# A change to a kernel

A Trainium2 kernel in raw Bass. Each change is traced through the code before it is run; then its result is given, and at the end why.

## The inputs

From the reference program:

~~~python
kernel_name = 'mk_gnn_resnorm_d2_gnn_r32_f093d8'
~~~

The reference program's inputs, by name, type and shape:

~~~text
x: float32 [50000, 128]
src: int32 [75000]
dst: int32 [75000]
L0_gnn_Wl0: float32 [128, 128]
L0_gnn_Wr0: float32 [128, 128]
L0_gnn_att0: float32 [128]
L0_gnn_b0: float32 [128]
L0_gnn_Wl1: float32 [128, 128]
L0_gnn_Wr1: float32 [128, 128]
L0_gnn_att1: float32 [128]
L0_gnn_b1: float32 [128]
L0_gnn_Wl2: float32 [128, 128]
L0_gnn_Wr2: float32 [128, 128]
L0_gnn_att2: float32 [128]
L0_gnn_b2: float32 [128]
L1_gnn_W1: float32 [128, 128]
L1_gnn_b1: float32 [128]
L1_gnn_WA: float32 [128, 128]
L1_gnn_WB: float32 [4, 128]
L1_gnn_W2: float32 [128, 256]
L1_gnn_b2: float32 [128]
~~~

## The kernel

This version passes the check below. Parts that the changes do not touch are left out, as marked.

~~~python
import concourse.bass as bass
from concourse import mybir
from contextlib import ExitStack
F32 = mybir.dt.float32
I32 = mybir.dt.int32
ALU = mybir.AluOpType
ACT = mybir.ActivationFunctionType
AX = mybir.AxisListType
P = 128
D = 128
N = 50000
E = 75000
MIX = 4
K = 8
COLS = -(-E // (P * 2 * K)) * 2 * K
CHUNKS = COLS // K
# ... lines 17 to 20 left out
NJ = N // P
KN = 3
NCHUNKS = NJ // KN
# ... lines 24 to 29 stand in the diff
    def __init__(self, eng, sem):
        self.eng, self.sem, self.n = eng, sem, 0
    def link(self, ins):
        self.n += 1
        ins.then_inc(self.sem, 1)
        self.eng.wait_ge(self.sem, self.n)
# ... lines 36 to 41 stand in the diff
        self.eng.sem_inc(self.sem, 1)
        self.eng.wait_ge(self.sem, self.n + 1)
        self.eng.sem_clear(self.sem)
        self.n = 0
def run_bodies(eng, count, body):
    body(0, first=True, last=False)
    with eng.Fori(1, count - 1, 1) as i:
        body(i, first=False, last=False)
    body(count - 1, first=False, last=True)
def build(nc, t, out):
    ctx = ExitStack()
    with ctx:
        def sb(name, shape, dt=F32):
            return ctx.enter_context(nc.sbuf_tensor(name, shape, dt))
        def sem(name):
# ... lines 57 to 63 stand in the diff
        ident = sb("ident", [P, P])
        ones = sb("ones", [P, P])
        wlr = sb("wlr", [P, 3, 2 * D])
# ... lines 67 to 73 left out
        w2t = sb("w2t", [P, 2, D])
        b1_col = sb("b1_col", [P, 1])
# ... lines 76 to 81 stand in the diff
        mult = sb("mult", [P, COLS])
        head = sb("head", [P, COLS])
# ... lines 84 to 89 stand in the diff
        run_max = sb("run_max", [P, COLS + 1])
        run_sum = sb("run_sum", [P, COLS + 1])
        wide = sb("wide", [P, COLS])
        with ExitStack() as scope:
            edge_in = scope.enter_context(nc.sbuf_tensor("edge_in", [P, COLS + 2], I32))
            src_in = scope.enter_context(nc.sbuf_tensor("src_in", [P, COLS], I32))
            w_in = scope.enter_context(nc.sbuf_tensor("w_in", [P, 5 * D], F32))
# ... lines 97 to 107 stand in the diff
            weights_turned = sem("weights_turned")
            diag_made = sem("diag_made")
            nodes_spread = sem("nodes_spread")
            take_made = sem("take_made")
            take_turned = sem("take_turned")
            setup_chain = sem("setup_chain")
# ... lines 114 to 120 stand in the diff
                        sp.dma_start(edge_in[0:FULL, 1:COLS + 1], main).then_inc(edges_in, 16)
                        sp.dma_start(edge_in[FULL:FULL + 1, 1:REST + 1],
                                     dst[FULL * COLS:E].rearrange("(p c) -> p c", p=1)).then_inc(edges_in, 16)
                        sp.dma_start(edge_in[1:FULL + 1, 0:1], main[:, COLS - 1:COLS]).then_inc(edges_in, 16)
                        sp.dma_start(edge_in[0:FULL - 1, COLS + 1:COLS + 2], main[1:FULL, 0:1]).then_inc(edges_in, 16)
                        sp.dma_start(edge_in[FULL - 1:FULL, COLS + 1:COLS + 2],
                                     dst[FULL * COLS:FULL * COLS + 1].rearrange("(p c) -> p c", p=1)).then_inc(edges_in, 16)
                        sp.dma_start(src_in[0:FULL, :],
# ... lines 129 to 134 stand in the diff
                        for l in range(3):
                            act.dma_start(wlr[:, l, 0:D], t[f"L0_gnn_Wl{l}"]).then_inc(weights_in, 16)
                            act.dma_start(wlr[:, l, D:2 * D], t[f"L0_gnn_Wr{l}"]).then_inc(weights_in, 16)
                            act.dma_start(att[:, l, :], t[f"L0_gnn_att{l}"].unsqueeze(0).broadcast_to([P, D])).then_inc(weights_in, 16)
                            act.dma_start(gat_bias[:, l:l + 1], t[f"L0_gnn_b{l}"].unsqueeze(1)).then_inc(weights_in, 16)
                        act.dma_start(b1_col[:, :], t["L1_gnn_b1"].unsqueeze(1)).then_inc(weights_in, 16)
                    act.dma_start(b2_rows[:, :], t["L0_gnn_b2"].unsqueeze(0).broadcast_to([P, D])).then_inc(weights_in, 16)
                    act.dma_start(ob_rows[:, :], t["L1_gnn_b2"].unsqueeze(0).broadcast_to([P, D])).then_inc(weights_in, 16)
# ... lines 143 to 156 left out
                def _(pe):
                    pe.wait_ge(consts_made, 4)
                    pe.wait_ge(weights_in, 16 * 19)
                    for j in range(4):
                        pe.transpose(ps_w[:, j * D:(j + 1) * D], w_in[:, j * D:(j + 1) * D], ident[:, :]).then_inc(weights_turned, 1)
                    pe.transpose(ps_w2[:, 0:MIX], w_in[0:MIX, 4 * D:5 * D], ident[0:MIX, 0:MIX]).then_inc(weights_turned, 1)
                    pe.wait_ge(diag_made, 1)
                    pe.matmul(ps_g[:, 0:P], ones[:, :], diag[:, :], start=True, stop=True).then_inc(nodes_spread, 1)
                    pe.wait_ge(take_made, 1)
                    pe.transpose(ps_g[:, P:2 * P], take[:, :], ident[:, :]).then_inc(take_turned, 1)
                @block.vector
                def _(dve):
# ... lines 169 to 174 stand in the diff
                    chain.mark(dve.tensor_copy(gather_idx[:, 0:COLS], src_in[:, ::-1]))
                    chain.link(dve.tensor_copy(edge_dst[:, :], edge_in[:, ::-1]))
                    here, before, after = edge_dst[:, 1:COLS + 1], edge_dst[:, 0:COLS], edge_dst[:, 2:COLS + 2]
# ... lines 178 to 185 left out
                    chain.link(dve.tensor_scalar(wide[:, :], wide[:, :], -1.0, 1.0, ALU.mult, ALU.add))
                    chain.link(dve.scalar_tensor_tensor(head[:, :], here, first_dst[:, 0:1], wide[:, :], ALU.is_equal, ALU.mult))
                    chain.link(dve.tensor_reduce(small[:, 0:1], head[:, :], AX.X, ALU.add))
# ... lines 189 to 194 stand in the diff
                    dve.wait_ge(consts_made, 4)
                    dve.tensor_scalar(diag[:, :], ident[:, :], first_dst[:, 0:1], None, ALU.mult).then_inc(diag_made, 1)
# ... lines 197 to 207 left out
        tables = [t["x"]] + gat_table
        signals = GatSignals(lambda name: sem(f"gat_{name}"))
        for l in range(3):
# ... lines 211 to 218 stand in the diff
                             dict(ident=ident, b2_rows=b2_rows, w1t=w1t, b1_col=b1_col))
        with ExitStack() as scope:
            mixing_pass(nc, scope, hidden, agg_table,
                        dict(ident=ident, gather_idx=gather_idx, scatter_idx=scatter_idx, cont=cont,
                             head=head, count=count, inv_count=inv_count,
                             fix_idx=fix_idx, take=take, wat=wat, wbt=wbt, wide=wide))
        with ExitStack() as scope:
            node_pass_out(nc, scope, agg_table, hidden, normed, out,
                          dict(ident=ident, ob_rows=ob_rows, w2t=w2t))
def gather(pool, dst, table, idx):
    return pool.indirect_dma_start(dst, None, table[:, :], bass.IndirectOffsetOnAxis(ap=idx, axis=0))
# ... lines 230 to 235 stand in the diff
        self.seed_turned = sem("seed_turned")
        self.seed_evacuated = sem("seed_evacuated")
        self.seed_projected = sem("seed_projected")
        self.idx_staged = sem("idx_staged")
        self.gathered = [sem(f"gathered{s}") for s in range(2)]
        self.turned = sem("turned")
        self.evacuated = sem("evacuated")
        self.projected = sem("projected")
        self.xlr_ready = sem("xlr_ready")
        self.summed = sem("summed")
        self.drop_ready = sem("drop_ready")
        self.grown_ready = sem("grown_ready")
# ... lines 248 to 254 stand in the diff
        self.fix_gathered = sem("fix_gathered")
        self.fix_scattered = sem("fix_scattered")
        self.fix_dve = sem("fix_dve")
        self.fix_pe = sem("fix_pe")
        self.fix_act = sem("fix_act")
def gat_layer(nc, scope, sg, l, table_in, table_out, w, att_rows, bias, c):
    def sb(name, shape, dt=F32):
        return scope.enter_context(nc.sbuf_tensor(f"g{l}_{name}", shape, dt))
    def ps(name):
        return scope.enter_context(nc.psum_tensor(f"g{l}_{name}", [P, 512], F32))
    rows = [sb(f"rows{s}", [P, K, D]) for s in range(2)]
    rows_t = [sb(f"rows_t{h}", [P, 4 * P]) for h in range(2)]
    xlr = [sb(f"xlr{s}", [P, K, 2 * D]) for s in range(2)]
    xr_kept = sb("xr_kept", [P, D])
    mixed = sb("mixed", [P, K, D])
    score = sb("score", [P, K])
# ... lines 271 to 283 stand in the diff
    ps_b = [ps(f"ps_b{j}") for j in range(2)]
    diag = sb("diag", [P, 2 * P])
    share = sb("share", [P, P + 1])
    share_t = sb("share_t", [P, P])
    fixed = sb("fixed", [P, D])
    st = sb("st", [P, 8])
    def activate(act, dst, src):
        if bias is None:
            return act.activation(dst, src, ACT.Copy)
        return act.activation(dst, src, ACT.Relu, bias=bias)
    BODIES = CHUNKS // 2
    DONE, TURNS = l * CHUNKS, l * BODIES
    with nc.Block() as block:
# ... lines 297 to 328 stand in the diff
            pe.transpose(ps_b[0][:, 0:P], rows[1][:, 0, :], c["ident"][:, :]).then_inc(sg.seed_turned, 1)
            pe.wait_ge(sg.seed_evacuated, l + 1)
            pe.matmul(ps_b[0][:, P:2 * P], rows_t[0][:, 0:P], w[:, D:2 * D], start=True, stop=True).then_inc(sg.seed_projected, 1)
            def body(i, first, last):
                for s in range(2):
                    n = i * 2 + s
                    at = n + DONE
                    pe.wait_ge(sg.gathered[s], (i + (TURNS + 1)) * (16 * K))
                    for h in range(2):
                        if not (first and s == 0):
                            pe.wait_ge(sg.evacuated, at * 2 - 1 + h)
                        for k in range(4):
                            ins = pe.transpose(ps_t[h][:, k * P:(k + 1) * P], rows[s][:, 4 * h + k, :], c["ident"][:, :])
                        ins.then_inc(sg.turned, 1)
                    for j in range(4):
# ... lines 344 to 347 left out
                        for k in range(2):
                            kk = (2 * j + k) % 4
                            ins = pe.matmul(ps_x[j][:, k * 2 * D:(k + 1) * 2 * D],
# ... lines 351 to 354 left out
        def _(act):
# ... lines 356 to 370 left out
            def body(i, first, last):
                for s in range(2):
                    n = i * 2 + s
                    at = n + DONE
# ... lines 375 to 381 left out
                    for k in range(K):
                        act.wait_ge(sg.share_ready, at + 1)
                        act.activation(part[:, k, :], xlr[s][:, k, 0:D], ACT.Copy,
                                       scale=new_share[:, k:k + 1]).then_inc(sg.part_ready, 1)
            run_bodies(act, BODIES, body)
        @block.vector
        def _(dve):
# ... lines 389 to 463 stand in the diff
            own_max, own_sum, top, own_share, total, inv = (st[:, j:j + 1] for j in range(6))
            last_max, last_sum = c["run_max"][:, COLS:COLS + 1], c["run_sum"][:, COLS:COLS + 1]
            chain.mark(dve.tensor_scalar(diag[:, 0:P], c["ident"][:, :], last_max, None, ALU.mult))
            chain.settle()
            dve.tensor_scalar(diag[:, P:2 * P], c["ident"][:, :], last_sum, None, ALU.mult).then_inc(sg.fix_dve, 1)
            chain.link(dve.tensor_tensor(c["wide"][:, :], c["run_max"][:, 1:COLS + 1], c["head"][:, :], ALU.mult))
            chain.link(dve.tensor_reduce(own_max, c["wide"][:, :], AX.X, ALU.add))
            chain.link(dve.tensor_tensor(c["wide"][:, :], c["run_sum"][:, 1:COLS + 1], c["head"][:, :], ALU.mult))
            chain.link(dve.tensor_reduce(own_sum, c["wide"][:, :], AX.X, ALU.add))
# ... lines 473 to 500 left out
        def _(pe):
            pe.wait_ge(sg.fix_dve, 5 * l + 1)
            pe.matmul(ps_b[1][:, 0:2 * P], c["ones"][:, :], diag[:, :], start=True, stop=True).then_inc(sg.fix_pe, 1)
# ... lines 504 to 510 stand in the diff
    def chunk(self, lag):
        return self.i * self.unroll + (self.u - lag)
    def slot(self, lag, ring):
        return (self.u - lag) % ring
    def turn(self, lag, ring):
        return self.i * (self.unroll // ring) + (self.u - lag) // ring
    def live(self, lag):
        n = self.chunk(lag)
        return not isinstance(n, int) or 0 <= n < self.total
# ... lines 520 to 538 stand in the diff
def is_tail(n):
    return isinstance(n, int) and n == NCHUNKS
def node_cols(n):
    return 1 if is_tail(n) else KN
def node_rows(table, n, store=False):
# ... lines 544 to 549 left out
class RowNorm:
    def __init__(self, sb, sem, rows, ring):
        self.rows, self.ring = rows, ring
# ... lines 553 to 568 left out
    def squares(self, act, v, lag=0):
# ... lines 570 to 572 left out
        for j in range(k):
            ins = act.activation(self.sq[:, r, j, :], self.rows[r][:, j, :], ACT.Square,
# ... lines 575 to 586 left out
    def normalise(self, dve, chain, v):
        n, r, k = v.chunk(2), v.slot(2, self.ring), node_cols(v.chunk(2))
        dve.wait_ge(self.rstd_ready, n + 1)
        for j in range(k):
            ins = dve.tensor_scalar(self.rows[r][:, j, :], self.rows[r][:, j, :], self.neg_mean[r][:, j:j + 1],
# ... lines 592 to 596 left out
def node_pass_hidden(nc, scope, x, gat_out, normed, hidden, c):
    def sb(name, shape, dt=F32):
        return scope.enter_context(nc.sbuf_tensor(f"nh_{name}", shape, dt))
    def ps(name):
        return scope.enter_context(nc.psum_tensor(f"nh_{name}", [P, 512], F32))
    def sem(name):
        return scope.enter_context(nc.semaphore(f"nh_{name}"))
    R = 8
    L = R
    total = NCHUNKS + 1
# ... lines 607 to 612 left out
    ps_y, ps_h, ps_b = ([ps(f"{name}{s}") for s in range(2)] for name in ("ps_y", "ps_h", "ps_b"))
# ... lines 614 to 617 left out
    turned = sem("turned")
# ... lines 619 to 625 left out
    chain_sem = sem("chain")
# ... lines 627 to 629 left out
            def step(v):
                if v.live(0):
                    n, r, k = v.chunk(0), v.slot(0, L), node_cols(v.chunk(0))
                    wait(sp, added, n - L + 1)
                    sp.dma_start(x_in[r][:, 0:k, :], node_rows(x, n)).then_inc(loaded[r], 16)
                    sp.dma_start(g_in[r][:, 0:k, :], node_rows(gat_out, n)).then_inc(loaded[r], 16)
                if v.live(8):
                    n, r, k = v.chunk(8), v.slot(8, R), node_cols(v.chunk(8))
                    sp.wait_ge(norm.y_ready, n + 1)
                    sp.dma_start(node_rows(normed, n, True), y[r][store_lo(n):P, 0:k, :]).then_inc(stored_y[r], 16)
                if v.live(9):
                    n, r, k = v.chunk(9), v.slot(9, R), node_cols(v.chunk(9))
                    sp.wait_ge(h_ready, n + 1)
                    sp.dma_start(node_rows(hidden, n, True), h[r][store_lo(n):P, 0:k, :]).then_inc(stored_h[r], 16)
# ... lines 644 to 652 left out
            def step(v):
                if v.live(0):
                    n, r, k = v.chunk(0), v.slot(0, L), node_cols(v.chunk(0))
                    pool.wait_ge(loaded[r], (v.turn(0, L) + 1) * 32)
                    pool.tensor_tensor(g_in[r][:, 0:k, :], g_in[r][:, 0:k, :],
                                       c["b2_rows"][:, :].unsqueeze(1).broadcast_to([P, k, D]),
                                       ALU.add).then_inc(biased, 1)
                if v.live(1):
                    norm.rstds(pool, v)
# ... lines 662 to 665 left out
            def step(v):
                if v.live(0):
                    n, r, q, k = v.chunk(0), v.slot(0, R), v.slot(0, L), node_cols(v.chunk(0))
                    dve.wait_ge(biased, n + 2)
                    wait(dve, stored_y[r], v.turn(0, R) * 16)
                    wait(dve, turned, n - R + 1)
                    dve.tensor_tensor(y[r][:, 0:k, :], x_in[q][:, 0:k, :], g_in[q][:, 0:k, :], ALU.add).then_inc(added, 1)
                    dve.wait_ge(added, n + 1)
                    norm.sums(dve, chain, v)
                if v.live(1):
                    norm.variances(dve, v)
                if v.live(2):
                    norm.normalise(dve, chain, v)
# ... lines 679 to 724 left out
def mixing_pass(nc, scope, hidden, agg_table, c):
    def sb(name, shape, dt=F32):
        return scope.enter_context(nc.sbuf_tensor(f"mx_{name}", shape, dt))
    def ps(name):
        return scope.enter_context(nc.psum_tensor(f"mx_{name}", [P, 512], F32))
    def sem(name):
        return scope.enter_context(nc.semaphore(f"mx_{name}"))
    R = 4
    K = KM
    MD = MIX * D
    LATE = 5
    rows = [sb(f"rows{r}", [P, K, D]) for r in range(R)]
    gidx = [sb(f"gidx{r}", [P, K], I32) for r in range(R)]
    sidx = [sb(f"sidx{r}", [P, K], I32) for r in range(R)]
# ... lines 739 to 747 left out
    outs = [sb(f"outs{r}", [P, K, D]) for r in range(R)]
    states = sb("states", [P, MIX + 1])
    own_small = sb("own_small", [P, MIX + 1])
    total = sb("total", [P, MD])
    fixed = sb("fixed", [P, D])
# ... lines 753 to 756 left out
    ps_b = ps("ps_b")
    idx_staged = sem("idx_staged")
    gathered = [sem(f"gathered{r}") for r in range(R)]
    turned = sem("turned")
# ... lines 761 to 770 left out
    mixed = sem("mixed")
    outs_ready = sem("outs_ready")
    scattered = [sem(f"scattered{r}") for r in range(R)]
    chain_sem = sem("chain")
    pool_passed = sem("pool_passed")
    fix_pe, fix_act, fix_dve, fix_scattered = sem("fix_pe"), sem("fix_act"), sem("fix_dve"), sem("fix_scattered")
# ... lines 777 to 781 left out
            def step(v):
                if v.live(0):
                    n, r = v.chunk(0), v.slot(0, R)
                    wait(pool, prod_ready, (n - (R - 1)) * K)
                    pool.wait_ge(idx_staged, n + 1)
                    pool.sem_inc(pool_passed, 1)
                    for k in range(K):
                        gather(pool, rows[r][:, k, :], hidden, gidx[r][:, k:k + 1]).then_inc(gathered[r], 16)
                if v.live(LATE):
                    n, r = v.chunk(LATE), v.slot(LATE, R)
                    pool.wait_ge(outs_ready, n + 1)
                    pool.sem_inc(pool_passed, 1)
                    for k in range(K):
                        scatter(pool, agg_table, sidx[r][:, k:k + 1], outs[r][:, k, :]).then_inc(scattered[r], 16)
# ... lines 796 to 872 left out
                dve.tensor_copy(gidx[n][:, :], c["gather_idx"][:, n * K:(n + 1) * K]).then_inc(idx_staged, 1)
# ... lines 874 to 880 left out
                dve.tensor_scalar(gidx[r][:, :], c["gather_idx"][:, bass.ds(c0 + R * K, K)], 0.0, None,
                                  ALU.add).then_inc(idx_staged, 1)
                wait(dve, own_added, n - 1)
                dve.tensor_tensor(head_diag[s][:, :, :], c["ident"][:, :].unsqueeze(1).broadcast_to([P, K, P]),
                                  c["head"][:, now].unsqueeze(2).broadcast_to([P, K, P]), ALU.mult).then_inc(diag_ready, 1)
# ... lines 886 to 910 left out
                    chain.mark(dve.tensor_scalar(sidx[r][:, :], c["scatter_idx"][:, bass.ds(n * K, K)], 0.0, None, ALU.add))
# ... lines 912 to 924 left out
            def step(v):
                if v.live(2):
                    prepare(v)
                for j in range(MIX):
                    if v.live(2):
                        accumulate(v, j)
                    if v.live(3):
                        contract(v, j)
# ... lines 933 to 957 left out
                chain.link(dve.tensor_tensor(c["wide"][:, :], series, c["head"][:, :], ALU.mult))
                chain.link(dve.tensor_reduce(own_small[:, m:m + 1], c["wide"][:, :], AX.X, ALU.add))
# ... lines 960 to 969 left out
def node_pass_out(nc, scope, agg_table, hidden, normed, out, c):
    def sb(name, shape, dt=F32):
        return scope.enter_context(nc.sbuf_tensor(f"no_{name}", shape, dt))
    def ps(name):
        return scope.enter_context(nc.psum_tensor(f"no_{name}", [P, 512], F32))
    def sem(name):
        return scope.enter_context(nc.semaphore(f"no_{name}"))
    R = 4
    L = 8
    total = NCHUNKS + 1
# ... lines 980 to 987 left out
    turned = sem("turned")
# ... lines 989 to 993 left out
    chain_sem = sem("chain")
# ... lines 995 to 997 left out
            def step(v):
                if v.live(0):
                    n, r, k = v.chunk(0), v.slot(0, L), node_cols(v.chunk(0))
                    wait(sp, added, n - L + 1)
                    for tile, table in ((parts[0][r], agg_table), (parts[1][r], hidden), (x_in[r], normed)):
                        sp.dma_start(tile[:, 0:k, :], node_rows(table, n)).then_inc(loaded[r], 16)
                if v.live(8):
                    n, r, k = v.chunk(8), v.slot(8, R), node_cols(v.chunk(8))
                    sp.wait_ge(norm.y_ready, n + 1)
                    sp.dma_start(node_rows(out, n, True), y[r][store_lo(n):P, 0:k, :]).then_inc(stored[r], 16)
# ... lines 1008 to 1014 left out
            def step(v):
                if v.live(0):
                    n, r, k = v.chunk(0), v.slot(0, L), node_cols(v.chunk(0))
                    pool.wait_ge(loaded[r], (v.turn(0, L) + 1) * 48)
                    pool.tensor_tensor(x_in[r][:, 0:k, :], x_in[r][:, 0:k, :],
                                       c["ob_rows"][:, :].unsqueeze(1).broadcast_to([P, k, D]),
                                       ALU.add).then_inc(biased, 1)
                if v.live(1):
                    norm.rstds(pool, v)
# ... lines 1024 to 1047 left out
            def step(v):
                if v.live(0):
                    n, s, k = v.chunk(0), v.slot(0, 2), node_cols(v.chunk(0))
                    for a in range(2):
                        act.wait_ge(turned, n * 2 + 1 + a)
                        wait(act, projected, n - 1)
                        act.activation(feat_t[a][s][:, 0:k * P], ps_f[a][s][:, 0:k * P], ACT.Gelu).then_inc(feat_ready, 1)
                if v.live(2):
                    norm.squares(act, v, 2)
# ... lines 1057 to 1092 left out
~~~

## The check

Each version is built for the chip and then run in the instruction-level simulator with its race detector on. The run must end, and the outputs must be finite and agree with the reference within bounds. A version can fail by a data race, a semaphore race, a deadlock, NaN or inf, wrong values, a read of memory that it has not written, or a refusal by the build. The simulator fills memory that was never written with NaN and refuses most reads of bytes that still belong to an earlier tile. The race detector takes semaphore waits and drains, with what follows from them, as order. Queue order serves between TensorE's matmuls and transposes, except in the row-tile case below; on another engine it does not order a compute instruction's write after an earlier compute instruction's read, whatever the distance. It also counts as data races, when nothing orders them, two engines on one PSUM bank and 32-partition quadrant, reads included; two matmuls from different row tiles of one tiling mode into one bank and quadrant; and two Pool instructions in which different Q7 cores both read or both write the same 16 partitions, the cores being counted from each operand's start partition. A wait on an engine's compute instruction covers its earlier compute instructions. Most reads of SBUF or PSUM bytes last written under another tensor's name are refused, padding included.

## Change 1, to the kernel above

~~~diff
--- before.py
+++ after.py
@@ -24,6 +24,11 @@
 TAIL = N - P * NJ
 BIG = 1.0e30
 SKIP = 65536.0
+PAIRS = COLS // 2
+KP = K // 2
+DUMP = N + 2
+ALONE = DUMP + 2 * P
+GAT_ROWS = ALONE + 2 * P
 EPS = 1e-05
 SLOPE = 0.2
 class Chain:
@@ -36,6 +41,10 @@
     def mark(self, ins):
         self.n += 1
         ins.then_inc(self.sem, 1)
+        return self.n
+    def after(self, n):
+        if n is not None:
+            self.eng.wait_ge(self.sem, n)
     def settle(self):
         self.eng.wait_ge(self.sem, self.n)
     def restart(self):
@@ -57,7 +66,7 @@
             return ctx.enter_context(nc.semaphore(name))
         def dram(name, shape):
             return nc.dram_tensor(name, shape, F32, kind="Internal").ap()
-        gat_table = [dram(f"gat_table{l}", (N, D)) for l in range(3)]
+        gat_table = [dram(f"gat_table{l}", (GAT_ROWS, D)) for l in range(3)]
         normed = dram("normed", (N, D))
         hidden = dram("hidden", (N, D))
         agg_table = dram("agg_table", (N, D))
@@ -76,6 +85,8 @@
         edge_dst = sb("edge_dst", [P, COLS + 2])
         gather_idx = sb("gather_idx", [P, COLS + 2 * K], I32)
         scatter_idx = sb("scatter_idx", [P, COLS], I32)
+        pair_idx = sb("pair_idx", [P, PAIRS], I32)
+        pick = sb("pick", [P, 3, PAIRS], I32)
         inherit = sb("inherit", [P, COLS], I32)
         cont = sb("cont", [P, COLS])
         pen = sb("pen", [P, COLS])
@@ -84,6 +95,7 @@
         count = sb("count", [P, COLS + 1])
         inv_count = sb("inv_count", [P, COLS])
         first_node = sb("first_node", [P, 1], I32)
+        own_row = sb("own_row", [P, 1], I32)
         fix_idx = sb("fix_idx", [P, 1], I32)
         take = sb("take", [P, P])
         take_pen = sb("take_pen", [P, P])
@@ -97,11 +109,15 @@
             first_dst = scope.enter_context(nc.sbuf_tensor("first_dst", [P, 1], F32))
             diag = scope.enter_context(nc.sbuf_tensor("diag", [P, P], F32))
             tri = scope.enter_context(nc.sbuf_tensor("tri", [P, P], F32))
-            small = scope.enter_context(nc.sbuf_tensor("small", [P, 4], F32))
+            small = scope.enter_context(nc.sbuf_tensor("small", [P, 8], F32))
+            both, only, dst_diff, pair_dst = (scope.enter_context(nc.sbuf_tensor(name, [P, PAIRS], F32))
+                                              for name in ("both", "only", "dst_diff", "pair_dst"))
             ps_w = scope.enter_context(nc.psum_tensor("ps_w", [P, 4 * D], F32))
             ps_w2 = scope.enter_context(nc.psum_tensor("ps_w2", [P, 4 * D], F32))
             ps_g = scope.enter_context(nc.psum_tensor("ps_g", [P, 4 * D], F32))
+            zeros = scope.enter_context(nc.sbuf_tensor("zeros", [P, 4 * D], F32))
             padded = sem("padded")
+            zeroed = sem("zeroed")
             edges_in = sem("edges_in")
             weights_in = sem("weights_in")
             consts_made = sem("consts_made")
@@ -114,7 +130,7 @@
             with nc.Block() as block:
                 @block.sync
                 def _(sp):
-                    sp.wait_ge(padded, 2)
+                    sp.wait_ge(padded, 3)
                     dst, src = t["dst"], t["src"]
                     main = dst[0:FULL * COLS].rearrange("(p c) -> p c", c=COLS)
                     with nc.allow_non_contiguous_dma(reason="one word of each run"):
@@ -129,6 +145,10 @@
                                      src[0:FULL * COLS].rearrange("(p c) -> p c", c=COLS)).then_inc(edges_in, 16)
                         sp.dma_start(src_in[FULL:FULL + 1, 0:REST],
                                      src[FULL * COLS:E].rearrange("(p c) -> p c", p=1)).then_inc(edges_in, 16)
+                    for table in gat_table:
+                        sp.dma_start(table[N:DUMP, :], zeros[0:2, 0:D]).then_inc(zeroed, 16)
+                        sp.dma_start(table[DUMP:GAT_ROWS, :].rearrange("(p j) d -> p (j d)", p=P), zeros[:, :]).then_inc(zeroed, 16)
+                    sp.wait_ge(zeroed, 16 * 6)
                 @block.scalar
                 def _(act):
                     with nc.allow_non_contiguous_dma(reason="biases, a word for each partition"):
@@ -169,6 +189,7 @@
                     chain = Chain(dve, setup_chain)
                     dve.memset(edge_in[:, :], N).then_inc(padded, 1)
                     dve.memset(src_in[:, :], 0).then_inc(padded, 1)
+                    dve.memset(zeros[:, :], 0.0).then_inc(padded, 1)
                     dve.wait_ge(edges_in, 16 * 7)
                     chain.mark(dve.memset(gather_idx[:, COLS:COLS + 2 * K], 0))
                     chain.mark(dve.memset(count[:, 0:1], 0.0))
@@ -189,6 +210,38 @@
                     chain.link(dve.tensor_scalar(small[:, 1:2], small[:, 0:1], -SKIP, SKIP, ALU.mult, ALU.add))
                     chain.mark(dve.tensor_tensor(fix_idx[:, :], first_dst[:, :], small[:, 1:2], ALU.add))
                     chain.mark(dve.tensor_scalar(first_node[:, :], first_dst[:, :], float(N - 1), None, ALU.min))
+                    def pairs(ap):
+                        p2 = ap.rearrange("p (c t) -> p c t", t=2)
+                        return p2[:, :, 0], p2[:, :, 1]
+                    (end_a, end_b), (dst_a, dst_b), (head_a, head_b) = pairs(wide[:, :]), pairs(here), pairs(head[:, :])
+                    chain.mark(dve.tensor_copy(pick[:, 1, :], end_a))
+                    chain.mark(dve.tensor_copy(pick[:, 2, :], end_b))
+                    chain.link(dve.tensor_tensor(both[:, :], end_a, end_b, ALU.mult))
+                    chain.mark(dve.tensor_scalar(pick[:, 0, :], both[:, :], -1.0, 1.0, ALU.mult, ALU.add))
+                    chain.link(dve.tensor_tensor(only[:, :], end_a, both[:, :], ALU.subtract))
+                    chain.link(dve.tensor_tensor(dst_diff[:, :], dst_a, dst_b, ALU.subtract))
+                    chain.link(dve.tensor_tensor(dst_diff[:, :], dst_diff[:, :], only[:, :], ALU.mult))
+                    chain.link(dve.tensor_tensor(pair_dst[:, :], dst_b, dst_diff[:, :], ALU.add))
+                    dve.wait_ge(consts_made, 4)
+                    chain.link(dve.tensor_reduce(small[:, 2:3], tri[:, :], AX.X, ALU.add))
+                    chain.link(dve.tensor_scalar(small[:, 3:4], small[:, 2:3], 2.0, float(DUMP), ALU.mult, ALU.add))
+                    chain.link(dve.tensor_scalar(small[:, 4:5], small[:, 2:3], 2.0, float(ALONE), ALU.mult, ALU.add))
+                    chain.link(dve.tensor_tensor(only[:, :], only[:, :], end_b, ALU.add))
+                    chain.link(dve.tensor_scalar(only[:, :], only[:, :], -1.0, 1.0, ALU.mult, ALU.add))
+                    chain.link(dve.tensor_scalar(dst_diff[:, :], pair_dst[:, :], -1.0, small[:, 3:4], ALU.mult, ALU.add))
+                    chain.link(dve.tensor_tensor(dst_diff[:, :], dst_diff[:, :], only[:, :], ALU.mult))
+                    chain.link(dve.tensor_tensor(pair_dst[:, :], pair_dst[:, :], dst_diff[:, :], ALU.add))
+                    chain.link(dve.tensor_tensor(only[:, :], head_a, head_b, ALU.add))
+                    chain.link(dve.tensor_scalar(both[:, :], both[:, :], -1.0, 1.0, ALU.mult, ALU.add))
+                    chain.link(dve.tensor_tensor(only[:, :], only[:, :], both[:, :], ALU.mult))
+                    chain.link(dve.tensor_scalar(dst_diff[:, :], pair_dst[:, :], -1.0, small[:, 4:5], ALU.mult, ALU.add))
+                    chain.link(dve.tensor_tensor(dst_diff[:, :], dst_diff[:, :], only[:, :], ALU.mult))
+                    chain.mark(dve.tensor_tensor(pair_idx[:, :], pair_dst[:, :], dst_diff[:, :], ALU.add))
+                    chain.link(dve.tensor_reduce(small[:, 5:6], only[:, :], AX.X, ALU.add))
+                    chain.link(dve.tensor_tensor(small[:, 6:7], small[:, 4:5], first_dst[:, :], ALU.subtract))
+                    chain.link(dve.scalar_tensor_tensor(small[:, 6:7], small[:, 6:7], small[:, 5:6], first_dst[:, :], ALU.mult, ALU.add))
+                    chain.link(dve.tensor_tensor(small[:, 7:8], small[:, 6:7], small[:, 3:4], ALU.subtract))
+                    chain.mark(dve.scalar_tensor_tensor(own_row[:, :], small[:, 7:8], small[:, 0:1], small[:, 3:4], ALU.mult, ALU.add))
                     chain.link(dve.memset(wide[:, :], 1.0))
                     chain.link(dve.tensor_tensor_scan(count[:, 1:COLS + 1], cont[:, :], wide[:, :], 0.0, ALU.mult, ALU.add))
                     chain.mark(dve.reciprocal(inv_count[:, :], count[:, 1:COLS + 1]))
@@ -211,8 +264,8 @@
             with ExitStack() as scope:
                 gat_layer(nc, scope, signals, l, tables[l], tables[l + 1], wlr[:, l, :], att[:, l, :],
                           gat_bias[:, l - 1:l] if l else None,
-                          dict(ident=ident, ones=ones, gather_idx=gather_idx, scatter_idx=scatter_idx,
-                               inherit=inherit, pen=pen, mult=mult, head=head, first_node=first_node,
+                          dict(ident=ident, ones=ones, gather_idx=gather_idx, inherit=inherit, pen=pen, mult=mult, head=head, first_node=first_node,
+                               own_row=own_row, pair_idx=pair_idx, pick=pick,
                                fix_idx=fix_idx, take_pen=take_pen, run_max=run_max, run_sum=run_sum, wide=wide))
         with ExitStack() as scope:
             node_pass_hidden(nc, scope, t["x"], gat_table[2], normed, hidden,
@@ -230,6 +283,8 @@
 def scatter(pool, table, idx, rows):
     return pool.indirect_dma_start(table[:, :], bass.IndirectOffsetOnAxis(ap=idx, axis=0), rows, None,
                                    bounds_check=N - 1, oob_is_err=False)
+def scatter_block(pool, table, idx, rows):
+    return pool.indirect_dma_start(table[:, :], bass.IndirectOffsetOnAxis(ap=idx, axis=0), rows, None)
 class GatSignals:
     def __init__(self, sem):
         self.seed_gathered = sem("seed_gathered")
@@ -248,7 +303,7 @@
         self.share_ready = sem("share_ready")
         self.part_ready = sem("part_ready")
         self.outs_ready = sem("outs_ready")
-        self.scattered = [sem(f"scattered{s}") for s in range(2)]
+        self.scattered = sem("scattered")
         self.chain = sem("chain")
         self.pool_passed = sem("pool_passed")
         self.dve_passed = sem("dve_passed")
@@ -271,13 +326,15 @@
     drop = sb("drop", [P, 2 * K])
     grown = sb("grown", [P, 2 * K])
     inv_sum = sb("inv_sum", [P, K])
-    old_share = sb("old_share", [P, K])
+    old_share = [sb(f"old_share{s}", [P, K]) for s in range(2)]
     new_share = sb("new_share", [P, K])
     tmp = sb("tmp", [P, K])
     part = sb("part", [P, K, D])
-    outs = [sb(f"outs{s}", [P, K, D]) for s in range(2)]
-    gidx = [sb(f"gidx{s}", [P, K], I32) for s in range(2)]
-    sidx = [sb(f"sidx{s}", [P, K], I32) for s in range(2)]
+    second = sb("second", [P, KP, D])
+    blocks = [sb(f"blocks{s}", [P, KP, 2, D]) for s in range(2)]
+    gidx = [sb(f"gidx{r}", [P, K], I32) for r in range(4)]
+    sidx = [sb(f"sidx{s}", [P, KP], I32) for s in range(2)]
+    picked = sb("picked", [P, 3, KP], I32)
     mask = sb("mask", [P, K], I32)
     ps_t = [ps(f"ps_t{h}") for h in range(2)]
     ps_x = [ps(f"ps_x{j}") for j in range(4)]
@@ -297,32 +354,36 @@
         @block.gpsimd
         def _(pool):
             gather(pool, rows[1][:, 0, :], table_in, c["first_node"][:, 0:1]).then_inc(sg.seed_gathered, 16)
-            def gather_chunk(s):
-                for k in range(K):
-                    gather(pool, rows[s][:, k, :], table_in, gidx[s][:, k:k + 1]).then_inc(sg.gathered[s], 16)
-            def scatter_chunk(s):
-                for k in range(K):
-                    scatter(pool, table_out, sidx[s][:, k:k + 1], outs[s][:, k, :]).then_inc(sg.scattered[s], 16)
             pool.wait_ge(sg.idx_staged, DONE + 1)
-            gather_chunk(0)
-            pool.wait_ge(sg.seed_turned, l + 1)
-            pool.wait_ge(sg.idx_staged, DONE + 2)
-            gather_chunk(1)
-            def body(i, first, last):
-                for s in range(2):
-                    n = i * 2 + s
-                    at = n + DONE
-                    if not last:
-                        pool.wait_ge(sg.turned, (at + 1) * 2)
-                        pool.wait_ge(sg.idx_staged, at + 3)
-                        pool.sem_inc(sg.pool_passed, 1)
-                        gather_chunk(s)
-                    pool.wait_ge(sg.outs_ready, at + 1)
+            scatter(pool, table_out, c["fix_idx"][:, 0:1], fixed[:, :]).then_inc(sg.fix_scattered, 16)
+            def step(v):
+                if v.live(0):
+                    n, s, r = v.chunk(0), v.slot(0, 2), v.slot(0, 4)
+                    if not isinstance(n, int) or n >= 2:
+                        pool.wait_ge(sg.turned, (n + (DONE - 1)) * 2)
+                    elif n == 1:
+                        pool.wait_ge(sg.seed_turned, l + 1)
+                    pool.wait_ge(sg.idx_staged, n + (DONE + 1))
                     pool.sem_inc(sg.pool_passed, 1)
-                    scatter_chunk(s)
-            run_bodies(pool, BODIES, body)
-            for s in range(2):
-                pool.wait_ge(sg.scattered[s], 16 * K * (TURNS + BODIES))
+                if v.live(4):
+                    pool.wait_ge(sg.outs_ready, v.chunk(4) + (DONE + 1))
+                    pool.sem_inc(sg.pool_passed, 1)
+                    if isinstance(v.chunk(4), int) and v.chunk(4) == 0:
+                        pool.wait_ge(sg.fix_scattered, 16 * (2 * l + 1))
+                for j in range(KP):
+                    if v.live(4):
+                        n, s = v.chunk(4), v.slot(4, 2)
+                        if not (isinstance(n, int) and n == 0 and j == 0):
+                            pool.wait_ge(sg.scattered, n * (16 * KP) + (DONE * KP + j) * 16)
+                            pool.sem_inc(sg.pool_passed, 1)
+                        scatter_block(pool, table_out, sidx[s][:, j:j + 1],
+                                      blocks[s][:, j, :, :].rearrange("p a d -> p (a d)")).then_inc(sg.scattered, 16)
+                    if v.live(0):
+                        s, r = v.slot(0, 2), v.slot(0, 4)
+                        for k in (2 * j, 2 * j + 1):
+                            gather(pool, rows[s][:, k, :], table_in, gidx[r][:, k:k + 1]).then_inc(sg.gathered[s], 16)
+            pipeline(pool, CHUNKS, 4, 4, 4, step)
+            pool.wait_ge(sg.scattered, 16 * KP * (DONE + CHUNKS))
         @block.tensor
         def _(pe):
             pe.wait_ge(sg.seed_gathered, 16 * (l + 1))
@@ -389,75 +450,166 @@
             chain = Chain(dve, sg.chain)
             chain.mark(dve.memset(c["run_max"][:, 0:1], -BIG))
             chain.mark(dve.memset(c["run_sum"][:, 0:1], 0.0))
-            chain.mark(dve.memset(outs[1][:, K - 1, :], 0.0))
-            dve.tensor_copy(gidx[0][:, :], c["gather_idx"][:, 0:K]).then_inc(sg.idx_staged, 1)
-            dve.tensor_copy(gidx[1][:, :], c["gather_idx"][:, K:2 * K]).then_inc(sg.idx_staged, 1)
+            chain.mark(dve.memset(second[:, KP - 1, :], 0.0))
+            chain.mark(dve.memset(blocks[1][:, KP - 1, 0, :], 0.0))
+            chain.link(dve.memset(fixed[:, :], 0.0))
+            for r in range(4):
+                dve.tensor_copy(gidx[r][:, :], c["gather_idx"][:, r * K:(r + 1) * K]).then_inc(sg.idx_staged, 1)
             dve.wait_ge(sg.seed_projected, l + 1)
             chain.mark(dve.tensor_copy(xr_kept[:, :], ps_b[0][:, P:2 * P]))
             chain.settle()
             chain.restart()
-            def body(i, first, last):
-                for s in range(2):
-                    n = i * 2 + s
-                    at = n + DONE
-                    c0 = n * K
-                    now = bass.ds(c0, K)
-                    new = bass.ds(c0 + 1, K)
-                    run_max, run_sum = c["run_max"], c["run_sum"]
-                    if not last:
-                        dve.wait_ge(sg.gathered[s], (i + (TURNS + 1)) * (16 * K))
-                        dve.tensor_scalar(gidx[s][:, :], c["gather_idx"][:, bass.ds(c0 + 2 * K, K)], 0.0, None,
+            run_max, run_sum = c["run_max"], c["run_sum"]
+            done = {}
+            def inherit_xr(v, k):
+                s = v.slot(0, 2)
+                prev = xr_kept[:, :] if k == 0 else xlr[s][:, k - 1, D:2 * D]
+                chain.after(done.get("xr"))
+                done["xr"] = chain.mark(dve.copy_predicated(xlr[s][:, k, D:2 * D],
+                                                            mask[:, k:k + 1].broadcast_to([P, D]), prev))
+            def state(v, k):
+                n, s, j = v.chunk(1), v.slot(1, 2), k // 2
+                if k % 2 == 0:
+                    prev, to = second[:, (j - 1) % KP, :], blocks[s][:, j, 1, :]
+                else:
+                    prev, to = blocks[s][:, j, 1, :], second[:, j, :]
+                dve.wait_ge(sg.part_ready, n * K + (DONE * K + k + 1))
+                chain.after(done.get("state"))
+                done["state"] = chain.mark(dve.scalar_tensor_tensor(to, prev, old_share[s][:, k:k + 1], part[:, k, :],
+                                                                    ALU.mult, ALU.add))
+            def choose(v, j, part_of):
+                if not v.live(1):
+                    return
+                s = v.slot(1, 2)
+                low, high = blocks[s][:, j, 0, :], blocks[s][:, j, 1, :]
+                kept = blocks[1 - s][:, KP - 1, 0, :] if j == 0 else blocks[s][:, j - 1, 0, :]
+                def where(row):
+                    return picked[:, row, j:j + 1].broadcast_to([P, D])
+                if part_of == 0:
+                    chain.after(done.get("low"))
+                    done["copied"] = chain.mark(dve.tensor_copy(low, kept))
+                elif part_of == 1:
+                    chain.after(done["copied"])
+                    done["first"] = chain.mark(dve.copy_predicated(low, where(1), high))
+                elif part_of == 2:
+                    chain.after(done["first"])
+                    done["high"] = chain.mark(dve.copy_predicated(high, where(0), kept))
+                else:
+                    chain.after(done["first"])
+                    if j == KP - 1:
+                        chain.after(done["high"])
+                    ins = dve.copy_predicated(low, where(2), second[:, j, :])
+                    if j < KP - 1:
+                        done["low"] = chain.mark(ins)
+                    else:
+                        ins.then_inc(sg.outs_ready, 1)
+            def step(v):
+                new_chunk, old_chunk = v.live(0), v.live(1)
+                n, s = v.chunk(0), v.slot(0, 2)
+                at = n + DONE
+                now, new = bass.ds(n * K, K), bass.ds(n * K + 1, K)
+                if new_chunk:
+                    dve.wait_ge(sg.gathered[s], (v.turn(0, 2) + (TURNS + 1)) * (16 * K))
+                    if not isinstance(n, int) or n + 4 < CHUNKS:
+                        dve.tensor_scalar(gidx[v.slot(0, 4)][:, :], c["gather_idx"][:, bass.ds((n + 4) * K, K)], 0.0, None,
                                           ALU.add).then_inc(sg.idx_staged, 1)
-                    chain.link(dve.tensor_copy(mask[:, :], c["inherit"][:, now]))
-                    dve.wait_ge(sg.xlr_ready, (at + 1) * 4)
+                    chain.after(done.get("xr"))
+                    done["mask"] = chain.mark(dve.tensor_copy(mask[:, :], c["inherit"][:, now]))
+                if old_chunk:
+                    m, q = v.chunk(1), v.slot(1, 2)
+                    if not isinstance(m, int) or m >= 2:
+                        dve.wait_ge(sg.scattered, (m + (DONE - 1)) * (16 * KP))
+                    if not isinstance(m, int) or m >= 1:
+                        dve.wait_ge(sg.outs_ready, m + DONE)
+                    chain.mark(dve.tensor_scalar(sidx[q][:, :], c["pair_idx"][:, bass.ds(m * KP, KP)], 0.0, None, ALU.add))
+                    done["picked"] = chain.mark(dve.tensor_copy(picked[:, :, :], c["pick"][:, :, bass.ds(m * KP, KP)]))
+                if new_chunk:
+                    dve.wait_ge(sg.xlr_ready, at * 4 + 4)
+                    chain.after(done["mask"])
                     dve.sem_inc(sg.dve_passed, 1)
-                    for k in range(K):
-                        prev = xr_kept[:, :] if k == 0 else xlr[s][:, k - 1, D:2 * D]
-                        chain.link(dve.copy_predicated(xlr[s][:, k, D:2 * D],
-                                                       mask[:, k:k + 1].broadcast_to([P, D]), prev))
-                    chain.link(dve.tensor_copy(xr_kept[:, :], xlr[s][:, K - 1, D:2 * D]))
+                for k in range(K):
+                    if new_chunk:
+                        inherit_xr(v, k)
+                    if old_chunk:
+                        state(v, k)
+                if old_chunk:
+                    chain.after(done["state"])
+                if new_chunk:
+                    chain.after(done["xr"])
+                    done["kept"] = chain.mark(dve.tensor_copy(xr_kept[:, :], xlr[s][:, K - 1, D:2 * D]))
+                choose(v, 0, 0)
+                if new_chunk:
+                    chain.after(done["kept"])
                     dve.tensor_tensor(mixed[:, :, :], xlr[s][:, :, 0:D], xlr[s][:, :, D:2 * D], ALU.add).then_inc(sg.summed, 1)
+                choose(v, 0, 1)
+                if new_chunk:
                     dve.wait_ge(sg.summed, at + 1)
-                    chain.link(dve.scalar_tensor_tensor(mixed[:, :, :], mixed[:, :, :], SLOPE, mixed[:, :, :], ALU.mult, ALU.max))
-                    chain.link(dve.tensor_tensor(mixed[:, :, :], mixed[:, :, :],
-                                                 att_rows.unsqueeze(1).broadcast_to([P, K, D]), ALU.mult))
-                    chain.link(dve.tensor_reduce(score[:, :], mixed[:, :, :], AX.X, ALU.add))
-                    chain.link(dve.tensor_tensor_scan(run_max[:, new], c["pen"][:, now], score[:, :],
-                                                      run_max[:, bass.ds(c0, 1)], ALU.add, ALU.max))
+                    chain.mark(dve.scalar_tensor_tensor(mixed[:, :, :], mixed[:, :, :], SLOPE, mixed[:, :, :], ALU.mult, ALU.max))
+                    leaky = chain.n
+                choose(v, 0, 2)
+                if new_chunk:
+                    chain.after(leaky)
+                    weighted = chain.mark(dve.tensor_tensor(mixed[:, :, :], mixed[:, :, :],
+                                                            att_rows.unsqueeze(1).broadcast_to([P, K, D]), ALU.mult))
+                choose(v, 0, 3)
+                if new_chunk:
+                    chain.after(weighted)
+                    scored = chain.mark(dve.tensor_reduce(score[:, :], mixed[:, :, :], AX.X, ALU.add))
+                choose(v, 1, 0)
+                if new_chunk:
+                    if not isinstance(n, int) or n >= 1:
+                        dve.wait_ge(sg.share_ready, at)
+                    chain.after(scored)
+                    top = chain.mark(dve.tensor_tensor_scan(run_max[:, new], c["pen"][:, now], score[:, :],
+                                                            run_max[:, bass.ds(n * K, 1)], ALU.add, ALU.max))
+                choose(v, 1, 1)
+                if new_chunk:
+                    chain.after(top)
                     chain.mark(dve.tensor_tensor(drop[:, K:2 * K], score[:, :], run_max[:, new], ALU.subtract))
-                    chain.link(dve.tensor_tensor(tmp[:, :], run_max[:, now], c["pen"][:, now], ALU.add))
+                    sunk = chain.mark(dve.tensor_tensor(tmp[:, :], run_max[:, now], c["pen"][:, now], ALU.add))
+                choose(v, 1, 2)
+                if new_chunk:
+                    chain.after(sunk)
                     dve.tensor_tensor(drop[:, 0:K], tmp[:, :], run_max[:, new], ALU.subtract).then_inc(sg.drop_ready, 1)
+                choose(v, 1, 3)
+                for part_of in range(3):
+                    choose(v, 2, part_of)
+                if new_chunk:
                     dve.wait_ge(sg.grown_ready, at + 1)
-                    chain.link(dve.tensor_tensor(grown[:, K:2 * K], grown[:, K:2 * K], c["mult"][:, now], ALU.mult))
-                    chain.link(dve.tensor_tensor_scan(run_sum[:, new], grown[:, 0:K], grown[:, K:2 * K],
-                                                      run_sum[:, bass.ds(c0, 1)], ALU.mult, ALU.add))
-                    chain.mark(dve.reciprocal(inv_sum[:, :], run_sum[:, new]))
-                    chain.link(dve.tensor_tensor(tmp[:, :], grown[:, 0:K], run_sum[:, now], ALU.mult))
-                    chain.link(dve.tensor_tensor(old_share[:, :], tmp[:, :], inv_sum[:, :], ALU.mult))
+                    fresh = chain.mark(dve.tensor_tensor(grown[:, K:2 * K], grown[:, K:2 * K], c["mult"][:, now], ALU.mult))
+                choose(v, 2, 3)
+                if new_chunk:
+                    chain.after(fresh)
+                    total = chain.mark(dve.tensor_tensor_scan(run_sum[:, new], grown[:, 0:K], grown[:, K:2 * K],
+                                                              run_sum[:, bass.ds(n * K, 1)], ALU.mult, ALU.add))
+                choose(v, 3, 0)
+                if new_chunk:
+                    chain.after(total)
+                    inverse = chain.mark(dve.reciprocal(inv_sum[:, :], run_sum[:, new]))
+                    carried = chain.mark(dve.tensor_tensor(tmp[:, :], grown[:, 0:K], run_sum[:, now], ALU.mult))
+                choose(v, 3, 1)
+                if new_chunk:
+                    chain.after(carried)
+                    chain.mark(dve.tensor_tensor(old_share[s][:, :], tmp[:, :], inv_sum[:, :], ALU.mult))
+                choose(v, 3, 2)
+                if new_chunk:
+                    chain.settle()
                     dve.tensor_tensor(new_share[:, :], grown[:, K:2 * K], inv_sum[:, :], ALU.mult).then_inc(sg.share_ready, 1)
-                    if not first:
-                        dve.wait_ge(sg.scattered[s], (i + TURNS) * (16 * K))
-                    chain.link(dve.tensor_scalar(sidx[s][:, :], c["scatter_idx"][:, now], 0.0, None, ALU.add))
-                    for k in range(K):
-                        prev = outs[1 - s][:, K - 1, :] if k == 0 else outs[s][:, k - 1, :]
-                        dve.wait_ge(sg.part_ready, at * K + (k + 1))
-                        ins = dve.scalar_tensor_tensor(outs[s][:, k, :], prev, old_share[:, k:k + 1], part[:, k, :],
-                                                       ALU.mult, ALU.add)
-                        if k < K - 1:
-                            chain.link(ins)
-                        else:
-                            ins.then_inc(sg.outs_ready, 1)
-                    dve.wait_ge(sg.outs_ready, at + 1)
+                choose(v, 3, 3)
+            def settle():
+                chain.settle()
                 chain.restart()
-            run_bodies(dve, BODIES, body)
+                done.clear()
+            pipeline(dve, CHUNKS, 4, 1, 4, step, settle)
+            dve.wait_ge(sg.outs_ready, DONE + CHUNKS)
     with nc.Block() as block:
         @block.gpsimd
         def _(pool):
-            gather(pool, fixed[:, :], table_out, c["first_node"][:, 0:1]).then_inc(sg.fix_gathered, 16)
+            gather(pool, fixed[:, :], table_out, c["own_row"][:, 0:1]).then_inc(sg.fix_gathered, 16)
             pool.wait_ge(sg.fix_dve, 5 * l + 5)
             pool.wait_ge(sg.fix_gathered, 16 * (l + 1))
             scatter(pool, table_out, c["fix_idx"][:, 0:1], fixed[:, :]).then_inc(sg.fix_scattered, 16)
-            pool.wait_ge(sg.fix_scattered, 16 * (l + 1))
+            pool.wait_ge(sg.fix_scattered, 16 * (2 * l + 2))
         @block.vector
         def _(dve):
             chain = Chain(dve, sg.chain)
@@ -504,7 +656,7 @@
             pe.wait_ge(sg.fix_dve, 5 * l + 3)
             pe.transpose(ps_b[0][:, 0:P], share[:, 0:P], c["ident"][:, :]).then_inc(sg.fix_pe, 1)
             pe.wait_ge(sg.fix_dve, 5 * l + 4)
-            pe.matmul(ps_b[1][:, 2 * P:3 * P], share_t[:, :], outs[1][:, K - 1, :], start=True, stop=True).then_inc(sg.fix_pe, 1)
+            pe.matmul(ps_b[1][:, 2 * P:3 * P], share_t[:, :], second[:, KP - 1, :], start=True, stop=True).then_inc(sg.fix_pe, 1)
 class Step:
     def __init__(self, i, u, unroll, total):
         self.i, self.u, self.unroll, self.total = i, u, unroll, total
@@ -520,19 +672,17 @@
 def pipeline(eng, total, unroll, lags, ring, step, after=None):
     first = -(-(lags + ring) // unroll)
     last = total // unroll
-    for v in range(first * unroll):
-        step(Step(v // unroll, v % unroll, unroll, total))
-        if after:
-            after()
-    with eng.Fori(first, last, 1) as i:
-        for u in range(unroll):
+    def group(i, steps):
+        for u in range(steps):
             step(Step(i, u, unroll, total))
         if after:
             after()
-    for v in range(last * unroll, total + lags):
-        step(Step(v // unroll, v % unroll, unroll, total))
-        if after:
-            after()
+    for i in range(first):
+        group(i, unroll)
+    with eng.Fori(first, last, 1) as i:
+        group(i, unroll)
+    for v in range(last * unroll, total + lags, unroll):
+        group(v // unroll, min(unroll, total + lags - v))
 def wait(eng, sem, value):
     if not isinstance(value, int) or value > 0:
         eng.wait_ge(sem, value)
~~~

### Trace

1. The diff, hunk by hunk.
- Constants: PAIRS, KP, DUMP, ALONE, GAT_ROWS. `Chain` gains `mark` returning a count, and `after`.
- Setup: `gat_table` grows to GAT_ROWS; new `pair_idx`, `pick`, `own_row`, `zeros`, semaphore `zeroed`; `padded` goes to 3; a long DVE chain is added.
- `scatter_block`; `scattered` becomes one semaphore.
- GAT tiles: `outs` goes, `second`, `blocks`, `picked`, four `gidx`, two `old_share` come.
- The Pool stream is a pipeline with lag 4, plus a zero scatter from `fixed`. The DVE stream is a pipeline with lag 1.
- The fix block uses `own_row`, `second` and `fix_scattered` 2l+2. `pipeline` calls `after` once per group.

2. Numbers. COLS = 37·16 = 592, CHUNKS = 74, BODIES = 37, PAIRS = 296, KP = 4. DUMP = 50002, ALONE = 50258, GAT_ROWS = 50514. The zero DMA covers 512 rows, 4 rows or 512 words per partition, which matches `zeros` [128, 512]. `zeroed` reaches 3·2·16 = 96, the value waited for. `padded` gets three increments from DVE memsets before `sp` loads. All closed.

3. Setup chain: does any read run ahead of its write? `only`, `dst_diff` and `pair_dst` are rewritten in place, each through `chain.link`, whose wait covers the earlier marks. `tri` is read after `consts_made` 4. Its contents are in left-out lines; a strict triangle gives row sums 0 to 127 and a largest index of 50258 + 254, so the block ends at 50513, inside the table. `chain.link(dve.memset(wide...))` follows linked readers of `wide`. Closed as far as printed.

4. Block meaning. Columns are reversed, so destinations descend. With both ends the block goes to `dst_b`, `high` stays the state of a. With one end, `high` takes `kept`, the row already finished above. A first-segment pair with one end goes to ALONE, so a partition does not write zeros over its neighbour's row. Pairs without an end go to DUMP + 2t. Given that every node has an edge, the rows of one DMA are disjoint. `own_row` picks ALONE or `first_dst`. Consistent.

5. Scatter order. Each block but the first of a layer (chunk 0, j=0) waits `n * (16 * KP) + (DONE * KP + j) * 16`: chunk 0, j=1 waits 16 in layer 0, chunk 5, j=2 waits 352, chunk 73, j=3 waits 4720; the end wait is 4736. DVE for chunk m waits (m-1)·64, which covers m-2, the former user of `blocks[q]`. Could this deadlock? DVE step n needs the scatter of chunk n-3, which Pool issues in step n+1; that step needs `turned` for n-1, `idx_staged` n+2 (staged at DVE step n-2 or earlier) and `outs_ready` for n-3, made in DVE step n-2. No cycle appears in the printed lines.

6. Shared tiles. `part` is rewritten by ACT after `share_ready` of the next chunk; before that increment stands `chain.settle()`, covering all eight `state` reads. `new_share` is rewritten after DVE has waited all eight `part_ready` of the older chunk. `tmp` is rewritten after `grown_ready`, which follows the `drop_ready` reader. `second` and `picked` are rewritten after the wait on `outs_ready`, m + DONE, which covers the earlier DVE readers. `old_share` alternates. These close.

7. Group handling of `pipeline`: `chain` runs on within a group and `settle` empties `done` at its end. The prologue now does what the loop body did. The DVE call has first = ceil(5/4) = 2 and last = 74 // 4 = 18, so steps 0–7 are static, n = 8–71 are in the loop, and steps 72–74 are static. The Pool call has static 0–7, loop 8–71, static 72–77.

8. `gidx` staging. Is `idx_staged` raised exactly 74 times per layer, as `DONE = l * CHUNKS` supposes? Four increments come from the initial copies. Each step then adds one under `if not isinstance(n, int) or n + 4 < CHUNKS`. Static n = 0–7 gives 8. In the loop n is not an int, so the left side is true for every n = 8–71: 64 increments. Static 72 and 73 give 76 < 74 and 77 < 74, both false. The sum is 4 + 8 + 64 = 76.

9. Check of the loop's end: `run_bodies` uses `Fori(1, count - 1, 1)` and runs `count - 1` afterwards, so the upper bound is excluded and n = 71 is the last. n = 70 and 71 stage chunks 74 and 75, which do not exist; the read ends at column 608, the width of `gather_idx`, so it is in bounds. The two surplus increments are real. The removed code had 2 + 36·2 = 74.

10. Effect in layer 0: Pool waits at most 74 and each early value is right, since increments run in chunk order. Layer 0 is unharmed. `GatSignals` is made once before the layer loop, and the values carry DONE, so the semaphore is cumulative; no printed line clears it.

11. Layer 1, DONE = 74. The semaphore starts at 76. Pool's `pool.wait_ge(sg.idx_staged, DONE + 1)` asks 75 and passes at once. Pool then scatters from `fixed[:, :]`, while DVE's `chain.link(dve.memset(fixed[:, :], 0.0))` is ordered with it only through `idx_staged`. Step n=0 asks 75 again and gathers through `gidx[0]`; n=1 asks 76 and uses `gidx[1]`. DVE may not have done those copies. No other wait joins DVE to Pool here: `seed_gathered` goes Pool to PE, and `seed_turned` PE to Pool.

12. Later chunks shift too: chunk n waits n + 75 but its copy is increment 76 + n + 1, so each wait is two copies short. For n = 2 the wait is 77, met by the copy into `gidx[0]`, while `gidx[2]` is the third. Layer 2 starts at 152 against DONE = 148 and is four short.

13. Which failure comes first? The wait is met by earlier increments already ordered by the block boundary, so it is not an ambiguous semaphore; what is missing is order between DVE's writes and the DMA's reads of `fixed` and `gidx`. The Trainium skill puts SWDGE first byte at about 1 µs, and the seed gather stands before the scatter, so the few short memsets may well land first; a stale-bytes refusal (G) is possible, but the absence of order holds on every schedule. The forecast is a data race in layer 1 between the DVE memset of `fixed` or the `gidx` copies and Pool's indirect DMAs.

Verdict before the run: it fails with a data race (chance of passing: 4 in 100).

### Result

The version failed with a data race.

~~~text
RaceCondition: Single-core race (core 0)
WRITE(g1_fixed) without proper synchronization with prior op READ(g1_fixed) that updates gat_fix_scattered to 48, but this WRITE only waited on gat_fix_scattered >= 32. The prior op is SDMA packets on SWDGE queue 0 (qPoolDynamic) engines 0,1,2,3,4,5,6,7,8,9,10,11,12,13,14,15 (#893 on engine 0).
Prior Instruction I-3419 :  PL DMACopy out=[dt.float32@gat_table1_set:[[128, 50514], [1, 128]]] in=[dt.float32@g1_fixed_set:[[128, 128], [1, 128]], dt.int32@fix_idx_set:[[1, 128], [1, 1]], R[Pool_val_49999_3417]] queue=qPoolDynamic mode=Copy oob_is_err=False cce_op=AluOpType.bypass single_packet=False ant_dge_precooked=False  update:S[gat_fix_scattered]+=16
Current Instruction I-4649 : DVE Memset out=[dt.float32@g1_fixed_set:[[128, 128], [1, 128]]] mode=Const constant=0  update:S[gat_chain]++1
~~~

## Trying a fix

Step 11 found it: surplus `idx_staged` increments let Pool's layer-1 zero scatter, instruction #893 raising `gat_fix_scattered` to 48, read `g1_fixed` before DVE's memset, which knows only 32. Pool's bases need 76 counts per layer, covering `gidx` in layers 1 and 2 too; the surplus copies stay.

~~~diff
--- before.py
+++ after.py
@@ -351,9 +351,10 @@
     BODIES = CHUNKS // 2
     DONE, TURNS = l * CHUNKS, l * BODIES
+    STAGED = l * (CHUNKS // 4 * 4 + 4)
     with nc.Block() as block:
         @block.gpsimd
         def _(pool):
             gather(pool, rows[1][:, 0, :], table_in, c["first_node"][:, 0:1]).then_inc(sg.seed_gathered, 16)
-            pool.wait_ge(sg.idx_staged, DONE + 1)
+            pool.wait_ge(sg.idx_staged, STAGED + 1)
             scatter(pool, table_out, c["fix_idx"][:, 0:1], fixed[:, :]).then_inc(sg.fix_scattered, 16)
             def step(v):
@@ -364,5 +365,5 @@
                     elif n == 1:
                         pool.wait_ge(sg.seed_turned, l + 1)
-                    pool.wait_ge(sg.idx_staged, n + (DONE + 1))
+                    pool.wait_ge(sg.idx_staged, n + (STAGED + 1))
                     pool.sem_inc(sg.pool_passed, 1)
                 if v.live(4):
~~~

The bases become 0, 76 and 152, so each wait names its own chunk's copy, and the first also follows the linked memset of `fixed`. Copies for chunks 74 and 75 remain in bounds, after the gathers that used their slots. Layer 0 ran up to this race with unchanged counts. The risk left is in what has not run: the later passes under the new `pipeline`, and `node_rows`, likely still right on the longer table. Chance of passing: 85 in 100.

The patched version passed the check.

The pass confirms a base of 76 for the simulator; the patched version was not run on a chip. It cures the fault: Pool again waits for this layer's memset and copies. Nothing of the change is given up, and no other printed place needs mending. The cause's "instruction #893" is misread: the message has "(#893 on engine 0)" for the SDMA packets, and the instruction is I-3419. The forecast's `node_rows` remark guesses at left-out lines.

## Why change 1 failed

The deciding rule comes from the code's count together with the message: a wait for at least a count accepts increments left over from an earlier layer. Before the change, `if not last` kept the staging copies equal to `DONE`'s step. By the Trainium skill's architecture overview, engines synchronize only through semaphores, so a chip has the same hazard: the first gathers could use stale `gidx`. Whether timing hides it was not run.

The trace in hindsight. Steps 8 and 9 decided it, and step 11 named the reported pair. Step 12's wait counts are right, but the exposure is narrower than it suggests: from n = 4, Pool's `outs_ready` wait for chunk n-4, made in DVE step n-3, already follows the copy into that `gidx`. The printed lines leave only the scatter from `fixed` and the gathers of chunks 0 to 3 unordered. The result settles step 13's doubt about a stale-bytes refusal: the race was reported first. Step 3 rests on the left-out `tri`, and step 4 on an assumption that every node has an edge. Step 4 also leaves out a third case of `own_row`: where `small[:, 0:1]` is 0, the partition has no head cell and `own_row` is `small[:, 3:4]`, its row in the DUMP area. The pass of the patched version supports the rest for the simulator only.

To carry over. When a semaphore runs on across layers, count its increments over prologue, loop and tail, with those that a guard such as `not isinstance(n, int)` lets through in the loop, and compare the sum with the per-layer base that the waits use.
